# A change to a kernel

A Trainium2 kernel in Tile. Each change is traced through the code before it is run; then its result is given, and at the end why.

## The inputs

From the reference program:

~~~python
kernel_name = 'mk_seq_preln_d2_jaxref_r8_3889a9'
~~~

The reference program's inputs, by name, type and shape:

~~~text
L0_attn_x: float32 [4, 512, 256]
L0_attn_w_project: float32 [768, 256]
L0_attn_w_out: float32 [256, 256]
L0_ffn_router_w: float32 [2048, 256]
L0_ffn_router_b: float32 [2048]
L0_ffn_expert_w: float32 [8, 256, 256]
L0_ffn_expert_b: float32 [8, 256]
L1_attn_w_qkv: float32 [3072, 256]
L1_attn_w_proj: float32 [256, 2048]
L1_ffn_gate_W_packed: int32 [2048, 128]
L1_ffn_gate_scales: float32 [2048, 8]
L1_ffn_up_W_packed: int32 [2048, 128]
L1_ffn_up_scales: float32 [2048, 8]
L1_ffn_down_W_packed: int32 [256, 1024]
L1_ffn_down_scales: float32 [256, 64]
~~~

## The kernel

This version passes the check below. Parts that the changes do not touch are left out, as marked.

~~~python
from contextlib import ExitStack
import concourse.bass as bass
import concourse.tile as tile
from concourse import mybir
from concourse._compat import with_exitstack
from concourse.masks import make_identity
F32 = mybir.dt.float32
BF16 = mybir.dt.bfloat16
I32 = mybir.dt.int32
AF = mybir.ActivationFunctionType
ALU = mybir.AluOpType
AX = mybir.AxisListType
PSUM = bass.MemoryType.PSUM
P = 128
HID = 256
NS, NB = 4, 512
NT = 16
NC = 4
NBLK = 4
EPS = 1e-5
NEG = -1.0e30
NH0 = 16
NE = 8
NKV, HPK = 4, 4
SCALE1 = 1.0 / (128.0**0.5)
NJ = 8
# ... lines 27 to 45 left out
):
    nc = tc.nc
    const = ctx.enter_context(tc.tile_pool(name="const", bufs=1))
    xres = const.tile([P, NT, HID], F32, name="xres")
    def load_x(j):
        nc.sync.dma_start(
            out=xres[:, 4 * j : 4 * j + 4, :], in_=x[:, 4 * j : 4 * j + 4, :]
        )
    for t, eng in ((0, nc.sync), (2, nc.scalar)):
        eng.dma_start(out=xres[:, t : t + 2, :], in_=x[:, t : t + 2, :])
    in_order = ctx.enter_context(ExitStack())
    order = {mybir.EngineType.PE, mybir.EngineType.DVE, mybir.EngineType.Pool}
    in_order.enter_context(tc.manual_schedule(engines=order))
    ident = const.tile([P, P], F32, name="ident")
    make_identity(nc, ident)
    eps_t = const.tile([P, 1], F32, name="eps_t")
    nc.vector.memset(eps_t, EPS)
    half_t = const.tile([P, 1], F32, name="half_t")
    nc.vector.memset(half_t, 0.5)
    minus_12 = const.tile([P, 1], F32, name="minus_12")
    nc.vector.memset(minus_12, -12.0)
    last_16 = const.tile([P, 1], F32, name="last_16")
    nc.vector.tensor_scalar(last_16, ident[:, P - 1 : P], 16.0, None, ALU.mult)
    mask32 = const.tile([P, 32], F32, name="mask32")
    nc.vector.tensor_reduce(
        mask32, ident.rearrange("p (t b) -> p b t", b=32), AX.X, ALU.add
    )
    fold8 = const.tile([P, 8], F32, name="fold8")
# ... lines 74 to 76 left out
    mask8 = const.tile([P, NS, 8], F32, name="mask8")
    nc.vector.tensor_copy(mask8, fold8.unsqueeze(1).to_broadcast([P, NS, 8]))
    dn = ctx.enter_context(ExitStack())
    ps_dn = dn.enter_context(tc.tile_pool(name="dn", bufs=2, space=PSUM))
    w_ffn0 = ctx.enter_context(ExitStack())
    wa = w_ffn0.enter_context(tc.tile_pool(name="w_ffn0", bufs=1, side="right"))
    rw = wa.tile([P, 2, NE, HID], F32, name="rw")
    ew = wa.tile([P, 2, NE, HID], F32, name="ew")
    b1 = w_ffn0.enter_context(tc.tile_pool(name="f0_1", bufs=1, side="right"))
    b2 = w_ffn0.enter_context(tc.tile_pool(name="f0_2", bufs=2, side="right"))
    b5 = w_ffn0.enter_context(tc.tile_pool(name="f0_5", bufs=5, side="right"))
    slot = 0
    def need(engine, cost, gap=0, cond=None):
        return engine, cost, gap, cond
    class Stream:
        def __init__(self, gen):
            self.gen, self.last = gen, slot
            self.next = next(gen, None)
        def ready(self, left):
            if self.next is None:
                return False
            engine, cost, gap, cond = self.next
            return left[engine] > 0 and slot >= self.last + gap and (cond is None or cond())
        def go(self):
            engine, cost = self.next[:2]
            self.last = slot
            self.next = next(self.gen, None)
            return engine, cost
    streams = []
    deferred = []
    def defer(emit):
        deferred.append((slot, emit))
    left = {"PE": 0.0, "DVE": 0.0}
    def fill(**budget):
        nonlocal slot
        slot += 1
        while deferred and deferred[0][0] < slot:
            deferred.pop(0)[1]()
        for engine, b in budget.items():
            left[engine] = min(left[engine], 0.0) + b
        again = True
        while again:
            again = False
            for stream in list(streams):
                while stream.ready(left):
                    engine, cost = stream.go()
                    left[engine] -= cost
                    again = True
                if stream.next is None:
                    streams.remove(stream)
    def rsqrt_guess(out, var, pool, n):
        v = pool.tile([P, 4], F32, tag="rs_v", name=f"rs_v{n}")
        i = pool.tile([P, 4], I32, tag="rs_i", name=f"rs_i{n}")
        nc.vector.tensor_scalar(v, var, EPS, None, ALU.add)
        nc.vector.tensor_scalar(i, v.bitcast(I32), 1, None, ALU.logical_shift_right)
        nc.vector.tensor_scalar(
            out.bitcast(I32), i, -1.0, float(0x5F3759DF), ALU.mult, ALU.add
        )
        return v
    def rsqrt_steps(eng, out, v, pool, n):
        u = pool.tile([P, 4], F32, tag="rs_u", name=f"rs_u{n}")
        w = pool.tile([P, 4], F32, tag="rs_w", name=f"rs_w{n}")
# ... lines 139 to 141 left out
        eng.tensor_tensor(w, w, u, ALU.mult)
        eng.tensor_scalar(w, w, 1.875, None, ALU.add)
        eng.tensor_tensor(out, out, w, ALU.mult)
        eng.tensor_tensor(u, out, out, ALU.mult)
# ... lines 146 to 149 left out
    def norm_pieces(j, pool, small, out, deinterleave=False, eng=None, cond=None):
        yield need("DVE", 1.0, cond=lambda: not normed and (cond is None or cond()))
        normed.append(j)
        st = small.tile([P, 4, 6], F32, tag="ln_st", name=f"ln_st{j}")
        mv = small.tile([P, 4, 2], F32, tag="ln_mv", name=f"ln_mv{j}")
        rs = small.tile([P, 4], F32, tag="ln_rs", name=f"ln_rs{j}")
        for t in range(4):
            if t == 2:
                yield need("DVE", 1.0)
            nc.vector.bn_stats(st[:, t, :], xres[:, 4 * j + t, :])
            nc.vector.bn_aggr(mv[:, t, :], st[:, t, :])
        eng = eng or nc.gpsimd
        yield need("DVE", 0.6 if eng is nc.gpsimd else 2.6)
        v = rsqrt_guess(rs, mv[:, :, 1], small, j)
        rsqrt_steps(eng, rs, v, small, j)
        xn = pool.tile([P, 4, HID], F32, tag="xn", name=f"xn{j}")
        for t in range(4):
            if t % 2 == 0:
                yield need("DVE", 0.9, 2 if not t and eng is nc.gpsimd else 0)
            src, dst = xres[:, 4 * j + t, :], xn[:, t, :]
            if deinterleave:
                src = src.rearrange("p (k two) -> p two k", two=2)
                dst = dst.rearrange("p (two k) -> p two k", two=2)
            nc.vector.tensor_scalar(
                dst, src, mv[:, t, 0:1], rs[:, t : t + 1], ALU.subtract, ALU.mult
            )
        out.append(xn)
    def layernorm(j, pool, small, deinterleave=False):
        out = []
        for _ in norm_pieces(j, pool, small, out, deinterleave, nc.vector):
            pass
        normed.clear()
        return out[0]
    def transposed(xn, hc, ps_pool, tag, name):
        ps = ps_pool.tile([P, 4, P], F32, tag=tag, name=name)
        for t in range(4):
            nc.tensor.transpose(ps[:, t, :], xn[:, t, hc * P : (hc + 1) * P], ident)
        return ps
    def normed_T(j, pool, small, ps_pool, tag, deinterleave=False, out_pool=None):
        xn = layernorm(j, pool, small, deinterleave)
        xT = (out_pool or pool).tile([P, 2, 512], F32, tag="xT", name=f"xT{j}")
        for hc in range(2):
            ps = transposed(xn, hc, ps_pool, tag, f"xT_ps{j}_{hc}")
            nc.scalar.copy(xT[:, hc, :], ps.rearrange("p t q -> p (t q)"))
        return xT
    def add_residual(g, ps):
        nc.vector.tensor_tensor(xres[:, g, :], xres[:, g, :], ps, ALU.add)
    xTs = {}
    def dense(ps, g, w, pair):
        xT = xTs[g // 4]
        for hc in range(2):
            nc.tensor.matmul(
                ps, lhsT=xT[:, hc, (g % 4) * P : (g % 4 + 1) * P],
                rhs=w[:, hc, 2 * pair : 2 * pair + 2, :].rearrange("p e o -> p (e o)"),
                start=hc == 0, stop=hc == 1,
            )
    loaded, folded = {}, set()
    def fold_pieces():
        for i, w in enumerate((rw, ew)):
            for c in range(4):
                yield need(
                    "DVE", 1.4,
                    cond=lambda i=i, c=c: slot >= max(loaded.get((i, c), slot) + 4, 9),
                )
                ps = ps_dn.tile([P, 2, HID], F32, tag="dn", name=f"fold{i}_{c}")
                nc.tensor.matmul(
                    ps.rearrange("p e o -> p (e o)"), lhsT=sel[:, 4 * i + c, :], rhs=bp,
                    start=True, stop=True,
                )
                for hc in range(2):
                    to = w[:, hc, 2 * c : 2 * c + 2]
                    nc.vector.tensor_tensor(to, to, ps, ALU.add)
                folded.add((i, c))
    logits, weights, halves = {}, {}, {}
    products_left = 8 * NT
    def hidden_pieces(b):
        out = []
        done = (4 * b - 5, 1)
        yield from norm_pieces(
            b, b1, b2, out, eng=None if b else nc.vector, cond=lambda: b < 2 or done in halves
        )
        xT = b2.tile([P, 2, 512], F32, tag="xT", name=f"xT{b}")
        for hc in range(2):
            yield need("PE", 0.5, 1 - hc)
            ps = transposed(out[0], hc, ps_dn, "dn", f"xT_ps{b}_{hc}")
            ps = ps.rearrange("p t q -> p (t q)")
            if hc:
                nc.scalar.activation(xT[:, hc, :], ps, AF.Identity, bias=last_16)
            else:
                nc.scalar.copy(xT[:, hc, :], ps)
        normed.clear()
        xTs[b] = xT
    def logit_pieces():
        nonlocal products_left
        for g in range(NT):
            for pair in range(4):
                yield need(
                    "PE", 1.85,
                    cond=lambda g=g, pair=pair, at=(g - 0.9 + 0.22 * pair if g > 1 else 0.0):
                    g // 4 in xTs and (0, pair) in folded and (g < 2 or g - 2 in weights) and made() >= at,
                )
                if not pair:
                    lg = b2.tile([P, NE, HID], F32, tag="lg", name=f"lg{g}")
                ps = ps_dn.tile([P, 512], F32, tag="dn", name=f"lg_ps{g}_{pair}")
# ... lines 254 to 257 left out
                )
            logits[g] = lg, slot
    def result_pieces():
        nonlocal products_left
        for h in range(NT):
            for pair in range(4):
                yield need(
                    "PE", 1.85,
                    cond=lambda h=h, pair=pair: (1, pair) in folded
                    and h in weights and weights[h][1] < slot
                    and (pair < 2 or added.get((h, 0), slot) < slot)
                    and (pair or not h or added.get((h - 1, 1), slot) < slot)
                    and (made() >= h + 1 + 0.22 * pair or not logits),
                )
                c = weights[h][0]
                if pair % 2 == 0:
                    part = b1.tile([P, 4, HID], F32, tag="part", name=f"part{h}_{pair}")
                ps = ps_dn.tile([P, 2, HID], F32, tag="dn", name=f"eo{h}_{pair}")
# ... lines 276 to 280 left out
                if pair % 2:
                    halves[h, pair // 2] = part, slot
    steps_made = 0
    def made():
        return steps_made / 17
    def counted(pieces):
        nonlocal steps_made
        for piece in pieces:
            yield piece
            steps_made += 1
    added = {}
    def addition_pieces():
        for g in range(NT):
            for half in range(2):
                yield need(
                    "DVE", 1.55,
                    cond=lambda k=(g, half): k in halves and halves[k][1] < slot,
                )
                part = halves[g, half][0]
                tt = nc.vector.tensor_tensor
                tt(part[:, 0:2], part[:, 0:2], part[:, 2:4], ALU.add)
                tt(part[:, 0], part[:, 0], part[:, 1], ALU.add)
                tt(xres[:, g, :], xres[:, g, :], part[:, 0], ALU.add)
                added[g, half] = slot
    def weight_pieces():
        tt, stt = nc.vector.tensor_tensor, nc.vector.scalar_tensor_tensor
        for g in range(NT):
            yield need("DVE", 1.25, cond=lambda: g in logits and logits[g][1] < slot)
            d = logits[g][0]
            hi4 = b1.tile([P, 4, HID], F32, tag="hi4", name=f"hi4_{g}")
            lo4 = b1.tile([P, 4, HID], F32, tag="lo4", name=f"lo4_{g}")
            m2 = b1.tile([P, HID], F32, tag="m2", name=f"m2_{g}")
            gap = b1.tile([P, HID], F32, tag="gap", name=f"gap_{g}")
            th = b1.tile([P, HID], F32, tag="th", name=f"th_{g}")
            w1 = b1.tile([P, HID], F32, tag="w1", name=f"w1_{g}")
            c1 = b2.tile([P, NE], F32, tag="c1", name=f"c1_{g}")
            sums = b2.tile([P, NE + 1], F32, tag="sums", name=f"sums_{g}")
            tt(hi4, d[:, 0:4], d[:, 4:8], ALU.max)
            yield need("DVE", 1.25)
            tt(lo4, d[:, 0:4], d[:, 4:8], ALU.min)
            yield need("DVE", 1.4)
            lo2, hi2 = lo4[:, 0:2], lo4[:, 2:4]
            tt(lo2, lo2, lo4[:, 2:4], ALU.max)
            tt(hi2, hi4[:, 0:2], hi4[:, 2:4], ALU.max)
            yield need("DVE", 1.4)
            tt(hi4[:, 0:2], hi4[:, 0:2], hi4[:, 2:4], ALU.min)
            tt(lo2, lo2, hi4[:, 0:2], ALU.max)
            yield need("DVE", 1.7)
            tt(gap, hi2[:, 0], hi2[:, 1], ALU.min)
            tt(m2, lo2[:, 0], lo2[:, 1], ALU.max)
            tt(m2, m2, gap, ALU.max)
            tt(gap, hi2[:, 0], hi2[:, 1], ALU.max)
            tt(gap, gap, m2, ALU.subtract)
            def lesser(th=th, gap=gap, w1=w1):
                nc.scalar.activation(th, gap, AF.Tanh, scale=0.5)
                nc.scalar.activation(w1, th, AF.Identity, bias=half_t, scale=0.5)
            defer(lesser)
            for e in (0, 4):
# ... lines 339 to 344 left out
            owing = b5.tile([P, HID], F32, tag="owing", name=f"owing_{g}_")
            nc.vector.tensor_scalar(gap, gap, 0.0, -1.0, ALU.is_equal, ALU.mult)
            stt(owing, th, -1.0, gap, ALU.add, ALU.add)
            nc.vector.memset(sums[:, NE : NE + 1], 0.0)
            for e in range(NE):
                def sum_up(e=e, owing=owing, sums=sums, g=g):
                    spare = b2.tile([P, HID], BF16, tag="spare", name=f"spare_{g}_{e}")
                    nc.scalar.activation(
                        spare, owing, AF.Relu, scale=-1.0, accum_out=sums[:, e : e + 1]
                    )
                defer(sum_up)
                yield need("DVE", 0.95, cond=lambda: len(deferred) < 4)
                junk = b2.tile([P, HID], BF16, tag="junk", name=f"junk_{g}_{e}")
                stt(junk, d[:, e], 0.0, w1, ALU.is_gt, ALU.mult, accum_out=c1[:, e : e + 1])
                if e < NE - 1:
                    less = b5.tile([P, HID], F32, tag="owing", name=f"owing_{g}_{e}")
# ... lines 361 to 364 left out
            stt(c1, sums[:, :NE], 0.5, c1, ALU.mult, ALU.add)
            weights[g] = c1, slot
            del logits[g]
    with ExitStack() as l0:
        w0 = l0.enter_context(tc.tile_pool(name="w_l0", bufs=1))
        a1 = l0.enter_context(tc.tile_pool(name="l0_1", bufs=1))
        a2 = l0.enter_context(tc.tile_pool(name="l0_2", bufs=2))
        a3 = l0.enter_context(tc.tile_pool(name="l0_3", bufs=3))
        ps_sc = l0.enter_context(tc.tile_pool(name="l0_sc", bufs=5, space=PSUM))
        ps_mm = l0.enter_context(tc.tile_pool(name="l0_mm", bufs=1, space=PSUM))
        wp = w0.tile([P, 2, 768], F32, name="wp")
        for hc in range(2):
            eng = nc.sync if hc else nc.scalar
            eng.dma_start(out=wp[:, hc, :], in_=w_project[hc * P : (hc + 1) * P, :])
        shift_row = mask32[:, 0:1]
        qk = w0.tile([P, 4, NBLK + 2, NS, P], F32, name="qk")
        maxes = [w0.tile([P, 4, 4, 32], F32, name=f"mx{i}") for i in range(2)]
        va = w0.tile([P, NBLK * NS * NH0 * 17 + 15], F32, name="va")
        per_block = NS * NH0 * 17
        wo = w0.tile([P, 2, HID], F32, name="wo")
        def blank(j, i):
            keys = qk[:, :, j].rearrange("p g s q -> p g (s q)")
            if i == 5:
                to = va.shape[1] if j == NBLK - 1 else (j + 1) * per_block
                nc.gpsimd.memset(va[:, j * per_block : to], 1.0)
            elif i:
                nc.gpsimd.memset(keys[32 * i - 32 : 32 * i - 31], 1.0)
            else:
                nc.gpsimd.memset(keys, 0.0)
        nc.vector.memset(va[:, :per_block], 1.0)
        nc.gpsimd.tensor_copy(
            qk[:, :, 0].rearrange("p g s q -> p g (s q)"),
            shift_row.unsqueeze(1).to_broadcast([P, 4, 512]),
        )
        nc.gpsimd.memset(qk[:, :, NBLK].rearrange("p g s q -> p g (s q)"), 0.0)
        ident_h = w0.tile([P, P], BF16, name="ident_h")
        nc.gpsimd.tensor_copy(ident_h, ident)
        later = w0.tile([P, P], BF16, name="later")
        nc.gpsimd.memset(later, 0.0)
        nc.gpsimd.affine_select(
            out=later, in_=later, compare_op=ALU.is_ge, fill=NEG,
            base=0, pattern=[[-1, P]], channel_multiplier=1,
        )
        bs = a3.tile([P, 2, 512], F32, tag="pt", name="bs")
        nc.vector.memset(bs, 0.0)
        rows = b1.tile([P, 12, P], BF16, tag="part", name="rows")
        sel = rows[:, :8]
        bp = rows[:, 8:].rearrange("p i q -> p (i q)")
        def blanks(xn):
            after = b2.tile([P, 1], F32, tag="rs_v", name="after")
            nc.gpsimd.tensor_copy(after, xn[:, 3, 0:1])
            for i in range(2):
                nc.gpsimd.memset(maxes[i], 0.0)
            nc.gpsimd.memset(qk[:, :, NBLK + 1].rearrange("p g s q -> p g (s q)"), 0.0)
            for i in range(6):
                blank(1, i)
        def bias_pieces():
            d = bs[0:96, 0]
            br = a3.tile([P, 512], F32, tag="pt", name="br")[0:96]
            bh = a1.tile([P, 512], BF16, tag="oq", name="bh")[0:96]
            nc.gpsimd.memset(bp, 0.0)
            nc.gpsimd.tensor_scalar(d, d, 0.0625, None, ALU.mult)
            nc.gpsimd.tensor_tensor(d, d, bs[0:96, 1], ALU.subtract)
            nc.gpsimd.tensor_copy(bh, d)
            nc.gpsimd.tensor_copy(bp[0:32], bh[0:32])
            yield
            nc.gpsimd.tensor_tensor(br, d, bh, ALU.subtract)
            nc.gpsimd.tensor_copy(bh, br)
            nc.gpsimd.tensor_copy(bp[32:64], bh[32:64])
            nc.gpsimd.tensor_tensor(br, br, bh, ALU.subtract)
            nc.gpsimd.tensor_copy(bp[64:96], br[64:96])
            yield
            for i in range(8):
                nc.gpsimd.tensor_copy(sel[:, i, :], mask32[:, i : i + 1].to_broadcast([P, P]))
        def load_pair(w, dram, n):
            e, hc = divmod(n, 2)
            tc.keep_in_program_order(
                nc.sync.dma_start(
                    out=w[:, hc, 2 * e : 2 * e + 2],
                    in_=dram[hc * P : (hc + 1) * P, 2 * e : 2 * e + 2],
                )
            )
        def project(j, xT, half, stage, i):
            at = 256 * (1 - i) + 128 * half
            ps = ps_dn.tile([P, 512], F32, tag="dn", name=f"qk_ps{j}_{half}_{i}")
            for hc in range(2):
                nc.tensor.matmul(
                    ps, lhsT=wp[:, hc, at : at + P],
                    rhs=xT[:, hc].rearrange("p s q -> p (s q)"), start=hc == 0, stop=hc == 1,
                )
            nc.scalar.copy(stage[:, i], ps)
            if i:
                to = 4 + j % 2
                for r in range(8):
                    h = 32 * (r % 4)
                    eng = nc.scalar if j == 0 and r % 2 else nc.sync
                    eng.dma_start(
                        out=qk[h + 1 : h + 17, 2 * half + r // 4, j : to + 1 : to - j].rearrange(
                            "p i s q -> p i (s q)"
                        ),
                        in_=stage[16 * r : 16 * r + 16],
                    )
        def values(j, xT, s):
            ps = ps_dn.tile([P, 2, HID], F32, tag="dn", name=f"v_ps{j}_{s}")
            for i in range(2):
                for hc in range(2):
                    nc.tensor.matmul(
                        ps[:, i], lhsT=xT[:, hc, s + i], rhs=wp[:, hc, 512:768],
                        start=hc == 0, stop=hc == 1,
                    )
            at = j * per_block
            to = va[:, at : at + per_block].rearrange("p (s h d) -> p s h d", s=NS, d=17)
            nc.scalar.copy(
                to[:, s : s + 2, :, 0:16], ps.rearrange("p s (h d) -> p s h d", d=16)
            )
        def inputs_T(j, xn, xT):
            for hc in range(2):
                yield need("PE", 0.5, 1 - hc)
                ps = transposed(xn, hc, ps_dn, "dn", f"x0_ps{j}_{hc}")
                copy = nc.vector.tensor_copy if j == 1 else nc.scalar.copy
                copy(
                    xT[:, hc].rearrange("p s (g b) -> p s g b", b=8),
                    ps.rearrange("p t q -> p (t q)").rearrange(
                        "p (g s b) -> p s g b", s=NS, b=8
                    ),
                )
            normed.clear()
        def projections(j, xT):
            if j == 2:
                for s in (0, 2):
                    yield need("PE", 1.75, s == 0)
                    values(j, xT, s)
            for half in range(2):
                if j or half:
                    stage = a1.tile([P, 2, 512], F32, tag="stage", name=f"stage{j}_{half}")
                else:
                    stage = unused("stage0", "p (i q) -> p i q", i=2)
                for i in range(2):
                    yield need(
                        "PE", 1.75, 0 if half or i else 1,
                        cond=lambda: j != 2 or done >= 4 and blanked >= 6,
                    )
                    project(j, xT, half, stage, i)
                if half == (not j) and j != 2:
                    for s in (0, 2):
                        yield need("PE", 1.75)
                        values(j, xT, s)
        def prepare(j):
            out = []
            yield from norm_pieces(j, b1, b2, out)
            xT = a1.tile([P, 2, NS, P], F32, tag="xT0", name=f"xT0_{j}")
            yield from inputs_T(j, out[0], xT)
            yield from projections(j, xT)
        def unused(name, pattern, **sizes):
            tile = b2.tile([P, NE, HID], F32, tag="lg", name=name)
            return tile.rearrange("p e o -> p (e o)")[:, :1024].rearrange(pattern, **sizes)
        AHEAD = 400
        batches = []
        for j in range(NBLK):
            n = (4, 2, 1, 1)[j]
            for s in range(NS):
                batches += [(j, s, range(g, g + n)) for g in range(0, 4, n)]
        NBT = len(batches)
        open_scores = {}
        def queries(j, g):
            return qk[:, g, 4 + j % 2]
        def greatest(n):
            j, s, gs = batches[n]
            nk = (j + 1) * P
            tiles = [ps_sc.tile([P, 512], F32, tag="sc", name=f"s1_{n}_{h}") for h in range(4)]
# ... lines 535 to 543 left out
        def mask(n):
# ... lines 545 to 547 left out
            for ps in tiles:
                for b in range(nb):
                    to = b * nk + j * P
                    nc.tensor.matmul(
                        ps[:, to : to + P], lhsT=ident_h, rhs=later,
                        start=False, stop=b == nb - 1,
                    )
            for h, ps in enumerate(tiles):
                nc.vector.tensor_reduce(
                    maxes[n % 2][:, :nb, h, 0],
                    ps[:, : nb * nk].rearrange("p (b k) -> p b k", b=nb), AX.X, ALU.max,
                )
        def shift(n):
            j, s, gs = batches[n]
            ps = ps_mm.tile([P, 4, P], F32, tag="mm", name=f"mxT_{n}")
            for b in range(len(gs)):
                nc.tensor.transpose(
                    ps[:, b], maxes[n % 2][:, b].rearrange("p h d -> p (h d)"), ident
                )
            g, nb = gs[0], len(gs)
            q = qk[:, g : g + nb, 4 + j % 2, s, :]
            nc.vector.tensor_tensor(q, q, ps[:, :nb], ALU.subtract)
        powers_of = {}
        def powers(n):
            j, s, gs = batches[n]
            nk, nb = (j + 1) * P, len(gs)
            tiles = [ps_sc.tile([P, 512], F32, tag="sc", name=f"s2_{n}_{h}") for h in range(4)]
# ... lines 575 to 585 left out
            for pair in range(2):
                pt = a3.tile([P, 2, 512], F32, tag="pt", name=f"pt_{n}_{pair}")
                for i in range(2):
                    nc.scalar.activation(
                        pt[:, i, : nb * nk], tiles[2 * pair + i][:, : nb * nk], AF.Exp, scale=0.25
                    )
                last = pt[:, :, : nb * nk].rearrange("p h (b k) -> p h b k", b=nb)[
                    :, :, :, j * P :
                ]
                pattern = [[0, 2], [0, nb], [1, P]]
                if nb == 1:
                    last, pattern = last[:, :, 0], [[0, 2], [1, P]]
                nc.gpsimd.affine_select(
                    out=last, in_=last, compare_op=ALU.is_ge, fill=0.0,
                    base=0, pattern=pattern, channel_multiplier=-1,
                )
                powers_of[n].append(pt)
        avs_of = {}
        def mixed(n):
            j, s, gs = batches[n]
            nb = len(gs)
            av = ps_mm.tile([P, 4, P], F32, tag="mm", name=f"av_{n}")
            for b, g in enumerate(gs):
                for c in range(j + 1):
                    for r in range(4):
                        at = c * per_block + (s * NH0 + 4 * g + r) * 17
                        of = (b * (j + 1) + c) * P
                        nc.tensor.matmul(
                            av[32 * r : 32 * r + 32, b], lhsT=va[:, at : at + 32],
                            rhs=powers_of[n][r // 2][:, r % 2, of : of + P],
                            start=b == 0 and c == 0, stop=b == nb - 1 and c == j,
                        )
            del powers_of[n]
            if gs[0] == 0:
                avs_of[j, s] = a2.tile([P, 4, P], F32, tag="avs", name=f"avs_{j}_{s}")
            nc.scalar.copy(avs_of[j, s][:, gs[0] : gs[0] + nb], av[:, :nb])
        aTs = {}
        def divided(j, s):
            yield need("PE", 0.5, 1)
            avs = avs_of.pop((j, s))
            ps = ps_dn.tile([P, NH0, 32], F32, tag="dn", name=f"av_T{j}_{s}")
# ... lines 627 to 630 left out
            rden = a2.tile([P, NH0], F32, tag="rden", name=f"rden_{j}_{s}")
            oq = a1.tile([P, NH0, 16], F32, tag="oq", name=f"oq_{j}_{s}")
            yield need("DVE", 0.7, 1)
            nc.vector.reciprocal(rden, ps[:, :, 16])
            nc.vector.tensor_tensor(
                oq, ps[:, :, 0:16], rden.unsqueeze(2).to_broadcast([P, NH0, 16]), ALU.mult
            )
            yield need("PE", 0.3, 1)
            if not s:
                aTs[j] = a1.tile([P, 2, 16, NS, 8], F32, tag="aT", name=f"aT{j}")
            ps = ps_dn.tile([P, 2, P], F32, tag="dn", name=f"oq_T{j}_{s}")
            for k in range(2):
                nc.tensor.transpose(
                    ps[:, k], oq[:, 8 * k : 8 * k + 8].rearrange("p h d -> p (h d)"), ident
                )
            nc.scalar.copy(aTs[j][:, :, :, s, :], ps.rearrange("p k (g b) -> p k g b", b=8))
            if s < NS - 1:
                return
            for t in (0, 2):
                yield need("PE", 1.75, 1 if j or not t else 0)
                ps = ps_dn.tile([P, 2, HID], F32, tag="dn", name=f"o0_{j}_{t}")
                for i in range(2):
# ... lines 653 to 663 left out
                nc.vector.tensor_tensor(both, both, ps, ALU.add)
            fold_at = streams.index(fold) if fold in streams else len(streams) - 4
            streams.insert(fold_at if j else 0, Stream(hidden_pieces(j)))
        ps = ps_mm.tile([P, 4, P], F32, tag="mm", name="idle")
        for i in range(3):
            nc.tensor.matmul(
                ps.rearrange("p b q -> p (b q)"), lhsT=ident, rhs=wp[:, 0, :512],
                start=not i, stop=i == 2,
            )
        load_x(1)
        both = [[], []]
        for j in range(2):
            for piece in norm_pieces(j, b1, b2, both[j], eng=nc.vector):
                pass
            normed.clear()
            if not j:
                xT = a1.tile([P, 2, NS, P], F32, tag="xT0", name="xT0_0")
# ... lines 681 to 689 left out
        mask(0)
        inputs = {1: Stream(projections(1, xT))}
        done = blanked = 0
        fold = Stream(fold_pieces())
        streams += [
            inputs[1], fold, Stream(addition_pieces()), Stream(counted(weight_pieces())),
            Stream(result_pieces()), Stream(logit_pieces()),
        ]
        for i in range(3):
            nc.sync.dma_start(out=bs[32 * i : 32 * i + 8], in_=bias)
        nc.sync.dma_start(out=wo, in_=w_out.rearrange("(k p) o -> p k o", p=P))
        load_x(2)
        split = bias_pieces()
        fill(PE=2.0, DVE=0.0)
        for n in range(NBT):
            j, s, gs = batches[n]
            if n in (1, 12):
                inputs[1 + (n + 12) // 12] = last = Stream(prepare(1 + (n + 12) // 12))
                streams.insert(0, last)
            if n + 1 < NBT and batches[n + 1][0] != j:
                while inputs[j + 1].next is not None:
                    fill(PE=2.0, DVE=2.0)
            with tc.high_priority(offset=AHEAD):
                if n + 1 < NBT:
                    greatest(n + 1)
                shift(n)
                if n + 1 < NBT:
                    mask(n + 1)
            fill(PE=(4.0, 2.0, 1.8, 1.6)[j], DVE=2.6)
            with tc.high_priority(offset=AHEAD):
                if n:
                    mixed(n - 1)
                powers(n)
            done += 1
            if n and batches[n - 1][2][-1] == 3:
                streams.insert(0, Stream(divided(*batches[n - 1][:2])))
            fill(PE=(4.0, 2.4, 2.2, 2.0)[j], DVE=2.6)
            if n < 4:
                w, dram = (rw, router_w) if n < 2 else (ew, expert_w)
                for i in range(4):
                    load_pair(w, dram, 4 * n % 8 + i)
                    loaded[n // 2, (4 * n % 8 + i) // 2] = slot
            next(split, None)
            if n < 12:
                blank(2 + n // 6, (n + 5) % 6)
                blanked += 1
            if n == 6:
                load_x(3)
        mixed(NBT - 1)
        last = Stream(divided(*batches[NBT - 1][:2]))
        streams.insert(0, last)
        while last.next is not None:
            fill(PE=2.0, DVE=2.6)
    def dequant_pieces(pool, once, n, packed, scales, to, defer=defer):
        wi = pool.tile([P, 2, HID], I32, tag="dq_w", name=f"dq_w{n}")
        sc = pool.tile([P, 2, HID], F32, tag="dq_s", name=f"dq_s{n}")
        for i in range(2):
            nc.sync.dma_start(out=wi[:, i], in_=packed[i])
            for b in range(8):
                nc.sync.dma_start(out=sc[16 * b : 16 * b + 16, i], in_=scales[i](b))
        mi = once.tile([P, 2, 2, HID], I32, tag="dq_m", name=f"dq_m{n}")
        si = once.tile([P, 2, 2, HID], I32, tag="dq_i", name=f"dq_i{n}")
        a = once.tile([P, 2, 2, HID], F32, tag="dq_a", name=f"dq_a{n}")
        over = once.tile([P, 2, 2, HID], F32, tag="dq_b", name=f"dq_b{n}")
        sign = once.tile([P, 2, 2, HID], F32, tag="dq_c", name=f"dq_c{n}")
# ... lines 755 to 757 left out
        yield need("DVE", 0.9)
        ts(mi[:, :, 0], wi, 7, None, ALU.bitwise_and)
        ts(mi[:, :, 1], wi, 4, 7, ALU.logical_shift_right, ALU.bitwise_and)
        defer(lambda: nc.scalar.activation(over, mi, AF.Relu, bias=minus_12, scale=2.0))
        yield need("DVE", 0.9)
        ts(si[:, :, 0], wi, 8, None, ALU.bitwise_and)
        ts(si[:, :, 1], wi, 4, 8, ALU.logical_shift_right, ALU.bitwise_and)
        defer(lambda: nc.scalar.activation(sign, si, AF.Identity, bias=half_t, scale=-0.125))
        yield need("DVE", 1.25)
        stt(a, mi, 4.0, mi, ALU.max, ALU.add)
        yield need("DVE", 1.25, 1)
        stt(a, a, -4.0, over, ALU.add, ALU.add)
        yield need("DVE", 1.25)
        tt(a, a, sign, ALU.mult)
        yield need("DVE", 1.3)
        tt(to, a, sc.unsqueeze(2).to_broadcast([P, 2, 2, HID]), ALU.mult)
    firsts = []
    def gate_up(ps, w, xT, jj, par):
        for half in range(2):
            nc.tensor.matmul(
                ps, lhsT=wgu[:, w, half, jj, par * P : (par + 1) * P], rhs=xT[:, half, :],
                start=half == 0, stop=half == 1,
            )
    with ExitStack() as l1:
        in_order.enter_context(tc.manual_schedule(engines={mybir.EngineType.Activation}))
        wb = l1.enter_context(tc.tile_pool(name="w_l1", bufs=1))
        wqkv = wb.tile([P, 2, NKV, HPK + 2, P], F32, name="wqkv")
        for hc in range(2):
            nc.sync.dma_start(out=wqkv[:, hc], in_=w_qkv[hc * P : (hc + 1) * P])
        wpj = wb.tile([P, NKV * HPK, HID], F32, name="wpj")
        nc.sync.dma_start(out=wpj, in_=w_proj.rearrange("(e p) h -> p e h", p=P))
        c1 = l1.enter_context(tc.tile_pool(name="l1_1", bufs=1))
        c2 = l1.enter_context(tc.tile_pool(name="l1_2", bufs=2))
        ps_a = l1.enter_context(tc.tile_pool(name="l1_a", bufs=4, space=PSUM))
        ps_y = l1.enter_context(tc.tile_pool(name="l1_y", bufs=1, space=PSUM))
        seen = mask8.rearrange("p s b -> p (s b)").unsqueeze(1).to_broadcast([P, 16, 32])
        state = {}
        def into_T(out, to, name):
            for hc in range(2):
                yield need("PE", 0.5, 1 - hc)
                ps = transposed(out[0], hc, ps_dn, "dn", f"{name}_ps{hc}")
                nc.scalar.copy(to[:, hc, :], ps.rearrange("p t q -> p (t q)"))
            normed.clear()
        def start_pieces(j):
            out = []
            yield from norm_pieces(j, c1, c1, out, cond=lambda: (4 * j + 3, 1) in added)
            xT = c2.tile([P, 2, 512], F32, tag="xT", name=f"xT1_{j}")
            yield from into_T(out, xT, f"xT1_{j}")
            v = c2.tile([P, 4, NKV, P], F32, tag="v", name=f"v{j}")
            for t in range(4):
                yield need("PE", 1.75, 0 if t else 1)
                ps = ps_dn.tile([P, 512], F32, tag="dn", name=f"v1_ps{j}_{t}")
                for hc in range(2):
# ... lines 811 to 816 left out
        def project1(p, h):
            j, kv = divmod(p, NKV)
            xT = state[j][0]
            if not h:
                qT = c1.tile([P, HPK, 512], F32, tag="qT", name=f"qT{p}")
                kT = c1.tile([P, 512], F32, tag="kT", name=f"kT1_{p}")
                state["qk"] = qT, kT
            qT, kT = state["qk"]
            ps = ps_dn.tile([P, 512], F32, tag="dn", name=f"qk1_ps{p}_{h}")
            for hc in range(2):
# ... lines 827 to 829 left out
                )
            nc.scalar.copy(kT if h == HPK else qT[:, h, :], ps)
        def score(p):
            qT, kT = state.pop("qk")
            ps = ps_dn.tile([P, 4, HPK, 32], F32, tag="dn", name=f"s1_{p}")
            for t in range(4):
                for c in range(NC):
                    at = t * P + 32 * c
                    nc.tensor.matmul(
                        ps[32 * c : 32 * c + 32, t], lhsT=kT[:, at : at + 32],
                        rhs=qT[:, :, at : at + 32], start=True, stop=True,
                    )
            state["s"] = ps
        def softmax_1(p):
            ps = state.pop("s")
            sm = c1.tile([P, 16, 32], F32, tag="sm", name=f"sm{p}")
# ... lines 846 to 849 left out
            sc = c1.tile([P, 16, 4], F32, tag="sc", name=f"sc{p}")
# ... lines 851 to 854 left out
            mx = c1.tile([P, 16], F32, tag="mx", name=f"mx1_{p}")
            ex = c1.tile([P, 16, 4], F32, tag="ex", name=f"ex{p}")
            nc.vector.tensor_reduce(mx, sc, AX.X, ALU.max)
            nc.vector.tensor_tensor(
                sc, sc, mx.unsqueeze(2).to_broadcast([P, 16, 4]), ALU.subtract
            )
            state["ex"] = ex, mx, sc
        def softmax_exp():
            ex, mx, sc = state["ex"]
            nc.scalar.activation(ex, sc, AF.Exp, scale=SCALE1)
        def softmax_2(p):
# ... lines 866 to 871 left out
            full = c1.tile([P, 16, NS, 8], F32, tag="full", name=f"full{p}")
# ... lines 873 to 877 left out
            pT = c1.tile([P, 4, HPK, 32], F32, tag="pT", name=f"pT{p}")
# ... lines 879 to 882 left out
        def mix(p):
            j, kv = divmod(p, NKV)
            v, pT = state[j][1], state.pop("p")
            avs = [
                ps_a.tile([P, 4, HPK, 32], F32, tag="a", name=f"a_{p}_{c}") for c in range(NC)
# ... lines 888 to 894 left out
            oT = c2.tile([P, HPK, 512], F32, tag="oT", name=f"oT{p}")
            oq = oT.rearrange("p h (t c q) -> p c t h q", c=NC, q=32)
            for c in range(NC):
                nc.scalar.copy(oq[:, c], avs[c])
            state["o"] = oT
        def output(p, t):
            j, kv = divmod(p, NKV)
            ys = state[j][2]
            if not kv and t % 2 == 0:
                ys.append(ps_y.tile([P, 2, HID], F32, tag=f"y{t // 2}", name=f"o1_{j}_{t}"))
            last = kv == NKV - 1
            for h in range(HPK):
                nc.tensor.matmul(
                    ys[t // 2][:, t % 2], lhsT=state["o"][:, h, t * P : (t + 1) * P],
                    rhs=wpj[:, HPK * kv + h, :],
                    start=kv == 0 and h == 0 and t % 2 == 0,
                    stop=last and h == HPK - 1 and t % 2 == 1,
                )
        def residuals(j):
            for i in range(2):
                both = xres[:, 4 * j + 2 * i : 4 * j + 2 * i + 2, :]
                nc.vector.tensor_tensor(both, both, state[j][2][i], ALU.add)
        def first_pieces(xT):
            out = []
            yield from norm_pieces(0, c1, c1, out, deinterleave=True)
            yield from into_T(out, xT, "xT2_0")
        def weight_in_pieces(dq, dq1):
            for q in range(NJ):
                yield from dequant_pieces(
                    dq, dq1, f"gu{q}",
                    [w[:, q].rearrange("p a k -> p (a k)") for w in (gate_w, up_w)],
                    [
                        lambda b, s=s: s[b : b + 1, q * 256 : (q + 1) * 256].to_broadcast([16, 256])
                        for s in (gate_s, up_s)
                    ],
                    wgu[:, :, :, q],
                )
        def first_products():
            for w in range(2):
                ps = ps_dn.tile([P, 512], F32, tag="dn", name=f"gu_first{w}")
                gate_up(ps, w, x_first, 0, 0)
                firsts.append(ps)
        NP = NBLK * NKV
        inputs = Stream(start_pieces(0))
        streams.insert(0, inputs)
        while inputs.next is not None:
            fill(PE=2.0, DVE=3.0)
        LAST = 2 * NKV
        share, freed = 0.0, False
        def between(dve=None):
            fill(PE=1.9 * share + 0.2, DVE=dve or 2.7 * share + 1.4)
        for p in range(-1, NP):
            j, kv = divmod(p, NKV)
            while p == LAST + 2 and (NT - 1, 1) not in added:
                fill(PE=2.0, DVE=3.0)
            if (NT - 1, 1) in added and not freed:
                freed = True
                w_ffn0.close()
                wc = ctx.enter_context(tc.tile_pool(name="w_ffn1", bufs=1, side="right"))
                wgu = wc.tile([P, 2, 2, NJ, 2 * P], F32, name="wgu")
                x_first = wc.tile([P, 2, 512], F32, name="x_first")
                dq = l1.enter_context(tc.tile_pool(name="l1_dq", bufs=2))
                dq1 = l1.enter_context(tc.tile_pool(name="l1_dq1", bufs=1))
                streams += [Stream(first_pieces(x_first)), Stream(weight_in_pieces(dq, dq1))]
            share = products_left / (9 * (LAST + 1 - p)) if p <= LAST else 0.0
            new = p + 1 < NP
            if p % NKV == 0 and j + 1 < NBLK:
                inputs = Stream(start_pieces(j + 1))
                streams.insert(0, inputs)
            if new and (p + 1) % NKV == 0:
                while inputs.next is not None:
                    fill(PE=2.0, DVE=3.0)
            for h in range(HPK + 1):
                if h == 2 and p >= 0:
                    mix(p)
                    if not new:
                        first_products()
                if new:
                    project1(p + 1, h)
                    between()
            for t in range(4):
                if p >= 0:
                    output(p, t)
                if not t and new:
                    between()
                    score(p + 1)
                elif t == 1 and new:
                    softmax_1(p + 1)
                    between(1.2)
                    softmax_exp()
                elif t == 2 and new:
                    softmax_2(p + 1)
                    between()
# ... lines 988 to 994 left out
    with ExitStack() as f1:
        wd_p = f1.enter_context(tc.tile_pool(name="f1_w", bufs=1))
        d2 = f1.enter_context(tc.tile_pool(name="f1_2", bufs=2))
        d1 = f1.enter_context(tc.tile_pool(name="f1_1", bufs=1))
        d3 = f1.enter_context(tc.tile_pool(name="f1_3", bufs=3))
        ps_gu = f1.enter_context(tc.tile_pool(name="f1_gu", bufs=2, space=PSUM))
        ps_o = f1.enter_context(tc.tile_pool(name="f1_o", bufs=2, space=PSUM))
        wd = wd_p.tile([P, NJ, 2, HID], F32, name="wd")
        def inner(j):
            xT = normed_T(j, d2, d2, ps_dn, "dn", deinterleave=True) if j else x_first
            it = d2.tile([P, NJ, 2, 512], F32, tag="it", name=f"it{j}")
            for jj in range(NJ):
                for par in range(2):
# ... lines 1008 to 1011 left out
                    else:
                        gp = ps_gu.tile([P, 512], F32, tag="g", name=f"g_{n}")
                        up = ps_gu.tile([P, 512], F32, tag="u", name=f"u_{n}")
                        gate_up(gp, 0, xT, jj, par)
                        gate_up(up, 1, xT, jj, par)
                    sq = d3.tile([P, 512], F32, tag="sq", name=f"sq_{n}")
                    th = d3.tile([P, 512], F32, tag="th", name=f"th_{n}")
# ... lines 1019 to 1038 left out
        def down(j, it):
            for t in range(4):
                ps = ps_o.tile([P, HID], F32, tag="o", name=f"y_{j}_{t}")
                for c in range(2 * NJ):
                    nc.tensor.matmul(
                        ps, lhsT=it[:, c // 2, c % 2, t * P : (t + 1) * P],
                        rhs=wd[:, c // 2, c % 2, :], start=c == 0, stop=c == 2 * NJ - 1,
                    )
                add_residual(4 * j + t, ps)
            nc.sync.dma_start(
                out=out[:, 4 * j : 4 * j + 4, :], in_=xres[:, 4 * j : 4 * j + 4, :]
            )
# ... lines 1051 to 1057 left out
def kernel(**inputs):
# ... lines 1059 to 1062 left out
    def inner_units(m):
        m = m.reshape(*m.shape[:-1], NJ, P, 2)
        return np.swapaxes(m, -1, -2)
# ... lines 1066 to 1093 left out
    for name, m in laid.items():
        m = np.ascontiguousarray(m)
        arrays[f"in_{name}"] = m
        args.append(
            nc.dram_tensor(
# ... lines 1099 to 1101 left out
    args.append(nc.dram_tensor("out_0", (P, NT, HID), F32, kind="ExternalOutput").ap())
# ... lines 1103 to 1108 left out
~~~

## The check

Each version is built for the chip and then run in the instruction-level simulator with its race detector on. The run must end, and the outputs must be finite and agree with the reference within bounds. A version can fail by a data race, a semaphore race, a deadlock, NaN or inf, wrong values, a read of memory that it has not written, or a refusal by the build. The simulator fills memory that was never written with NaN and refuses most reads of bytes that still belong to an earlier tile. Tile gives a tile its slot at its first write; tiles of one tag take their slots in the order in which the code first writes them, while other ready work may be reordered; a deadlock over slots is found when the kernel is built. The race detector takes semaphore waits and drains, with what follows from them, as order. Queue order serves between TensorE's matmuls and transposes, except in the row-tile case below; on another engine it does not order a compute instruction's write after an earlier compute instruction's read, whatever the distance. It also counts as data races, when nothing orders them, two engines on one PSUM bank and 32-partition quadrant, reads included; two matmuls from different row tiles of one tiling mode into one bank and quadrant; and two Pool instructions in which different Q7 cores both read or both write the same 16 partitions, the cores being counted from each operand's start partition. A wait on an engine's compute instruction covers its earlier compute instructions. Most reads of SBUF or PSUM bytes last written under another tensor's name are refused, padding included.

## Change 1, to the kernel above

~~~diff
--- before.py
+++ after.py
@@ -209,7 +209,7 @@
             for c in range(4):
                 yield need(
                     "DVE", 1.4,
-                    cond=lambda i=i, c=c: slot >= max(loaded.get((i, c), slot) + 4, 9),
+                    cond=lambda i=i, c=c: slot >= max(loaded.get((i, c), slot) + 4, 11),
                 )
                 ps = ps_dn.tile([P, 2, HID], F32, tag="dn", name=f"fold{i}_{c}")
                 nc.tensor.matmul(
@@ -490,9 +490,9 @@
                 )
             normed.clear()
         def projections(j, xT):
-            if j == 2:
+            if j > 1:
                 for s in (0, 2):
-                    yield need("PE", 1.75, s == 0)
+                    yield need("PE", 1.75, s == 0, cond=lambda: blanked > 6 * j - 12)
                     values(j, xT, s)
             for half in range(2):
                 if j or half:
@@ -502,16 +502,18 @@
                 for i in range(2):
                     yield need(
                         "PE", 1.75, 0 if half or i else 1,
-                        cond=lambda: j != 2 or done >= 4 and blanked >= 6,
+                        cond=lambda: j < 2 or done >= 8 * j - 12 and blanked >= 6 * j - 6,
                     )
                     project(j, xT, half, stage, i)
-                if half == (not j) and j != 2:
+                if half == (not j) and j < 2:
                     for s in (0, 2):
                         yield need("PE", 1.75)
                         values(j, xT, s)
         def prepare(j):
             out = []
-            yield from norm_pieces(j, b1, b2, out)
+            yield from norm_pieces(
+                j, b1, b2, out, cond=lambda: j == 2 or inputs[2].next is None
+            )
             xT = a1.tile([P, 2, NS, P], F32, tag="xT0", name=f"xT0_{j}")
             yield from inputs_T(j, out[0], xT)
             yield from projections(j, xT)
@@ -703,9 +705,10 @@
         fill(PE=2.0, DVE=0.0)
         for n in range(NBT):
             j, s, gs = batches[n]
-            if n in (1, 12):
-                inputs[1 + (n + 12) // 12] = last = Stream(prepare(1 + (n + 12) // 12))
-                streams.insert(0, last)
+            if n in (1, 8):
+                to = 2 if n == 1 else 3
+                inputs[to] = Stream(prepare(to))
+                streams.insert(0, inputs[to])
             if n + 1 < NBT and batches[n + 1][0] != j:
                 while inputs[j + 1].next is not None:
                     fill(PE=2.0, DVE=2.0)
@@ -729,10 +732,11 @@
                 for i in range(4):
                     load_pair(w, dram, 4 * n % 8 + i)
                     loaded[n // 2, (4 * n % 8 + i) // 2] = slot
-            next(split, None)
-            if n < 12:
-                blank(2 + n // 6, (n + 5) % 6)
+            for _ in range(1 + (not n) if n < 11 else 0):
+                blank(2 + blanked // 6, (blanked + 5) % 6)
                 blanked += 1
+            if n:
+                next(split, None)
             if n == 6:
                 load_x(3)
         mixed(NBT - 1)
~~~

### Trace

**Step 1. The diff, hunk by hunk.**
- `fold_pieces`: the slot floor moves from 9 to 11. It touches `ps_dn`, `sel`/`bp` (tile `rows`, tag "part"), `rw` and `ew`.
- `projections`: j=3 now also does `values` first, gated by `blanked > 6 * j - 12`. It touches `va`.
- `projections`, project gate: `done >= 8 * j - 12 and blanked >= 6 * j - 6`. It touches `qk` key block j and query block 4 + j%2.
- `prepare`: j=3's norm waits on `inputs[2].next is None`. It touches `xT0` (a1, one buffer).
- Main loop: `prepare(3)` is created at n=8 instead of n=12.
- Main loop: `blank` runs twice at n=0 and once for n=1..10. `next(split, None)` comes after it and only for n≥1. It touches `qk`, `va`, `bs`/`br` (tag "pt", a3, three buffers), `bh` (tag "oq", a1, one buffer), and `rows`.

**Step 2. Numbering.** `batches` gives j=0: n=0..3, j=1: n=4..11, j=2: n=12..27, j=3: n=28..43. The first `fill` is slot 1. The fills of n are then slots 2n+2 and 2n+3 while the `while inputs[...]` loop adds none. Stream `inputs[1]` has six PE pieces of 1.75. Slot 1 takes two (2.0 to -1.5), slot 2 takes two (2.5 to -1.0), and slot 3 takes two. It is finished before n=1, so n=3 adds no fills.

**Step 3. Is the fold still after its operands?** `bias_pieces` has two yields, so three `next` calls finish it, now at the ends of n=1, 2 and 3. The last comes after slot 9, and it writes `sel`. The floor of 11 puts `fold0_0` at slot 11 or later. Program order is right, and the changed constant matches the shift.

**Step 4. Do the blanks precede what fills them?** `blanked` is 2 after n=0, 6 after n=4, 7 after n=5 and 12 after n=10. The calls are (2,5), (2,0), ..., (2,4), (3,5), (3,0), ..., (3,4). `blanked > 0` means `blank(2, 5)` was issued, and `blanked > 6` means `blank(3, 5)` was. `blanked >= 6` and `>= 12` cover the key blocks. The twelve calls total the same as before. Closed by `blank(2 + blanked // 6, (blanked + 5) % 6)`.

**Step 5. Can project(3) overwrite live queries?** It writes query block 5, which j=1 uses through n=11. `done >= 12` holds only after `powers(11)` has been issued. For j=2 the gate is 4, after `powers(3)`. The traced accesses then order the write after the reads.

**Step 6. `xT0_3` against `xT0_2`.** With one buffer, `xT0_3` must first be written after the last read of `xT0_2` is issued. `inputs_T(3)` follows the norm, whose gate is `inputs[2].next is None`, and that is true only after `projections(2)` has issued everything. `inputs` is still the dict at that time. This one is sound.

**Step 7. The delayed split and tag "oq".** `bh = a1.tile([P, 512], BF16, tag="oq", name="bh")` shares one buffer with `oq = a1.tile([P, NH0, 16], F32, tag="oq", ...)` in `divided`. Does `bh` still finish before the first `oq`?
- Before the change, `bh` was written at the end of n=0 (after slot 3) and last read by `nc.gpsimd.tensor_tensor(br, br, bh, ALU.subtract)` at the end of n=1 (after slot 5).
- Now it is first written after slot 5, by `nc.gpsimd.tensor_copy(bh, d)`, and last used after slot 7 (end of n=2).
- `divided(0, 0)` is inserted at n=1, because `batches[0][2][-1] == 3`, after slot 4. Its first piece has gap 1 and goes in slot 5. Its second is `need("DVE", 0.7, 1)`, ready in slot 6. The stream is at index 0, the budget is DVE=2.6, and nothing stands ahead of it. So `oq_0_0` is written in slot 6, by `nc.vector.tensor_tensor(oq, ...)`.
- Its third piece, `need("PE", 0.3, 1)`, is ready in slot 7. There `divided(0, 1)` ahead of it takes 0.5 of 4.0, so the transposes of `oq_0_0` go in slot 7. Lines 627 to 630 are unseen, but the yields shown fix this timing.

Program order is therefore: `bh` written, `oq_0_0` written, `oq_0_0` transposed on PE, then the rest of the `bh` accesses. `oq_0_0` needs the only "oq" buffer, which is held until split's second part has run on Pool. That alone might be a stall rather than a cycle, if Pool could advance on its own.

**Step 8. Can Pool finish split's second part?** Its first instruction is `nc.gpsimd.tensor_tensor(br, d, bh, ALU.subtract)`, the first write of `br`, tag "pt" with three buffers. The order of first writes is `bs`, `pt_0_0`, `pt_0_1`, `pt_1_0`, `pt_1_1`, `pt_2_0`, `pt_2_1`, `br`. `bs` is an input of that very instruction (`d = bs[0:96, 0]`), so its buffer is still held. The other two hold `pt_2_0` and `pt_2_1`, which are written by `powers(2)` before the split call of n=2. They are read by `mixed(2)`, which is issued at n=3, after slot 8. So `br` waits for `mixed(2)` on TensorE.

**Step 9. Can `mixed(2)` run?** `order = {PE, DVE, Pool}` under `tc.manual_schedule` keeps these engines in written order. On PE, the transposes of `oq_0_0` (slot 7) come before `mixed(2)`, and they need `oq_0_0` written. The cycle is:
- DVE `oq_0_0` waits for `bh` to be released;
- the release waits for Pool's second split part, which starts with `br`;
- `br` waits for `pt_2_*` to be released by PE `mixed(2)`;
- `mixed(2)` stands behind the PE transposes of `oq_0_0`, which wait for DVE `oq_0_0`.

A second path closes it as well. `av_2` needs the single "mm" buffer of `mxT_3`, freed by the DVE subtract of `shift(3)`, which stands behind `oq_0_0` on DVE. The `high_priority` blocks enclose `shift` and `mixed`, but the PE path would have to be broken along with this one, against the written order of PE and DVE.

**Step 10. Why the old order had no cycle.** There `br` likewise waited on PE, for `mixed(1)`, issued at n=2 after slot 6. But `oq_0_0` came in slot 6, after every `bh` access, and its PE transposes came in slot 7, after `mixed(1)`. The rsqrt steps of `prepare(2)` were on Pool from slot 4, ahead of `br`. Nothing before `mixed(1)` on PE needed Pool past `br`.

**Step 11. Remaining places.** The new name `to` in the main loop is shadowed by locals in the printed helpers that use it. `last` is assigned again before its final use. No new operand kind appears, and no engine gains a PSUM access.

**Step 12. Weighing.** The gates on blanks, queries, `xT0` and the fold all hold. The one-iteration delay of `bias_pieces` makes `bh` straddle the first `oq`, in a single-buffer tag, while `br` depends on a later PE instruction. This follows from the order of the code and does not depend on run-time timing. The forecast is a slot deadlock found at build.

Verdict before the run: it deadlocks (chance of passing: 6 in 100).

### Result

The version deadlocked.

~~~text
DeadlockException: Deadlock detected!
Tile oq_0_0_591 (needed by I-651, InstTensorTensor from kernel.py::637) is waiting for a slot of tag 'oq' of pool 'l0_1' (bufs=1); all of that tag's slots are held by bh_598.
Tile br_597 (needed by I-733, InstTensorTensor from kernel.py::431) is waiting for a slot of tag 'pt' of pool 'l0_3' (bufs=3); all of that tag's slots are held by bs_135, pt_2_0_696, pt_2_1_700.
If the tiles on a line above must be live at the same time, raise bufs= for their tag or give some of them another tag.
  line 1107, in kernel: with tile.TileContext(nc) as tc:
~~~

## Trying a fix

Steps 7 to 9 found this fault: oq_0_0 (line 637) waits for bh_598, while br_597 (line 431) waits for bs_135, pt_2_0 and pt_2_1. The guard `if n:` delays split. Splitting from n=0 again keeps the new blanks and the earlier `prepare(3)`.

~~~diff
--- before.py
+++ after.py
@@ -736,6 +736,5 @@
                 blank(2 + blanked // 6, (blanked + 5) % 6)
                 blanked += 1
-            if n:
-                next(split, None)
+            next(split, None)
             if n == 6:
                 load_x(3)
~~~

The `bh` accesses are again written by the end of n=1, before `oq_0_0` in slot 6, and `br` waits only for `mixed(1)`, ahead of the slot 7 transposes. The fold floor of 11 stays late enough. No stream gate reads split, so the other emission stays as it was. The risk is a second fault, hidden so far, around the earlier `prepare(3)`; its gates look sound. Chance of passing: 79 in 100.

The patched version passed the check.

The run confirms the repair in the simulator; the patched version was not run on a chip. It cures the fault by putting the whole use of `bh` ahead of `oq_0_0`, and keeps the new blanks and the earlier `prepare(3)`. It gives up the one-batch delay of the split. The floor of 11, moved for that delay, now has two slots to spare; a return to 9 was not run.

## Why change 1 failed

A first write in a single-buffer tag waits until the earlier tile's last use is done. If that use depends on work written behind the waiting instruction, or behind its readers, on engines kept in order, neither the write nor that use can start. `tc.manual_schedule(engines=order)` fixes that order here. Before the change, the unguarded `next(split, None)` put every access of `bh`, and the matmuls that its second part waited for, ahead of the readers.

On a chip. The build stops while the instructions are being ordered, so no program exists and nothing reaches a chip.

The trace in hindsight. The forecast was right. Steps 7 to 9 decided it. Recounting slots 5, 6, 7 and 8, the six pieces of `inputs[1]` and the `blanked` values 2, 6, 7 and 12 gives the same figures.

The result answers step 9's doubt about `high_priority` in part: it did not let `mixed(2)` free its tiles, but the message does not say which of step 9's two paths held it. Step 10's "Nothing before `mixed(1)` on PE needed Pool past `br`" passes over `greatest` and `mask`, partly left out, and rests on the earlier pass; the patched version, which restores that timing of the split, agrees with it.

Steps 4 to 6 are not tested by the failure. The patched version keeps those gates and passes, which gives them support. Step 3's match between floor and split was right for the failing version; in the patched version the split ends after slot 7, so 11 is later than that match asks.

To carry over. When a generator that borrows buffers of a shared tag is resumed at another point, lay out the first write and last use of each borrowed tile against the later tile that must take its buffer. Then check whether releasing it needs, through another slot or otherwise, work written behind that later tile's first write, or behind its readers, on an engine kept in order.
